# Epilogue of a fused three-layer recurrent MLP: first-layer blocks released in two steps, variance and PSUM layout rearranged, pipeline shortened from twelve slots to eight

A Trainium2 kernel in raw Bass, reviewed for correctness before it was run.

## The reference

~~~python
import numpy as np
import jax
import jax.numpy as jnp
def _softmax(x, axis=-1):
    return jax.nn.softmax(x, axis=axis)
def _gelu(x):
    return jax.nn.gelu(x, approximate=True)
def _silu(x):
    return jax.nn.silu(x)
def _sigmoid(x):
    return jax.nn.sigmoid(x)
def _layernorm(x, axis=-1, eps=1e-05):
    m = jnp.mean(x, axis=axis, keepdims=True)
    v = jnp.var(x, axis=axis, keepdims=True)
    return (x - m) / jnp.sqrt(v + eps)
def _scatter_add(tgt, idx, src, axis=0):
    return tgt.at[idx].add(src)
def _segment_sum(src, seg, n):
    return jax.ops.segment_sum(src, seg, n)
kernel_name = 'mk_rec_standalone_d1_rec_r8_47949d'
def setup_inputs(seed: int=0):
    np.random.seed(seed)
    _w = jnp.asarray
    def _rec_inputs():
        import jax
        import jax.numpy as jnp
        _rk = jax.random.key(seed)
        r_x = jax.random.uniform(jax.random.fold_in(_rk, 1), (1024, 10240), jnp.float32, 0.0, 1)
        return r_x
    r_x = _rec_inputs()
    def _L0_rec_setup():
        import jax, jax.numpy as jnp
        import numpy as np
        F = 5120
        def leaky_relu(x):
            return jnp.maximum(0.05 * x, x)
        def layer_norm(x):
            mu = jnp.mean(x, axis=-1, keepdims=True)
            sigma = jnp.sqrt(jnp.mean((x - mu) ** 2, axis=-1, keepdims=True))
            return (x - mu) / sigma
        key = jax.random.key(seed)
        k_x, k1, k2, k3, k4 = jax.random.split(key, 5)
        B = 256
        x = jax.random.uniform(k_x, (B, 2 * F), dtype=jnp.float32)
        W1 = jax.random.normal(k1, (256, F), dtype=jnp.float32) * 0.01
        W2 = jax.random.normal(k2, (64, 256), dtype=jnp.float32) * 0.05
        W3 = jax.random.normal(k3, (8, 128), dtype=jnp.float32) * 0.1
        W4 = jax.random.normal(k4, (1, 8), dtype=jnp.float32) * 0.3
        return {'x': x, 'W1': W1, 'W2': W2, 'W3': W3, 'W4': W4}
    _L0_rec_all = _L0_rec_setup()
    _L0_rec_in = {k: v for k, v in _L0_rec_all.items() if k in ('W1', 'W2', 'W3', 'W4')}
    del _L0_rec_all
    return {'r_x': r_x, 'L0_rec_W1': _L0_rec_in['W1'], 'L0_rec_W2': _L0_rec_in['W2'], 'L0_rec_W3': _L0_rec_in['W3'], 'L0_rec_W4': _L0_rec_in['W4']}
def reference(r_x, L0_rec_W1, L0_rec_W2, L0_rec_W3, L0_rec_W4):
    import jax
    import jax.numpy as jnp
    def _L0_rec_ref(x, W1, W2, W3, W4):
        import jax, jax.numpy as jnp
        import numpy as np
        F = 5120
        def leaky_relu(x):
            return jnp.maximum(0.05 * x, x)
        def layer_norm(x):
            mu = jnp.mean(x, axis=-1, keepdims=True)
            sigma = jnp.sqrt(jnp.mean((x - mu) ** 2, axis=-1, keepdims=True))
            return (x - mu) / sigma
        x = x.reshape(-1, 2 * F)
        x1, x2 = (x[:, :F], x[:, F:])
        h1 = leaky_relu(layer_norm(x1 @ W1.T))
        h2 = leaky_relu(layer_norm(x2 @ W1.T))
        h1 = leaky_relu(layer_norm(h1 @ W2.T))
        h2 = leaky_relu(layer_norm(h2 @ W2.T))
        h = jnp.concatenate([h1, h2], axis=-1)
        h = leaky_relu(layer_norm(h @ W3.T))
        return h @ W4.T
    y = _L0_rec_ref(r_x, L0_rec_W1, L0_rec_W2, L0_rec_W3, L0_rec_W4)
    return y
_drawn_inputs = setup_inputs
def setup_inputs(seed=0):
    import zlib
    import numpy as np
    out = dict(_drawn_inputs(seed))
    spreads = {}
    factors = {}
    for name, (base, spread) in spreads.items():
        noise = np.random.default_rng([zlib.crc32(name.encode()), seed]).standard_normal(out[name].shape)
        drawn = base * np.exp(spread * noise) if base else spread * noise
        out[name] = jnp.asarray(drawn.astype(out[name].dtype))
    for name, factor in factors.items():
        out[name] = (out[name] * factor).astype(out[name].dtype)
    return out
~~~

## The kernel before

This version passed the check below.

~~~python
from contextlib import ExitStack
import concourse.bass as bass
from concourse import mybir
ALU = mybir.AluOpType
ACT = mybir.ActivationFunctionType
AX = mybir.AxisListType
F32 = mybir.dt.float32
F32R = mybir.dt.float32r
P = 128
F = 5120
N1, N2, N3 = 256, 64, 8
ROWS = 1024
CHUNKS = F // P
UC = 2
UNITS = CHUNKS // UC
RING = 4
ROUNDS = UNITS // RING
GR = 256
GROUPS = ROWS // GR
T = GR // P
GC = 2 * GR
TILES = ROWS // P
M = N1 // P
J = 2 * T
LEAK = 0.05
WARM_UP = 8
EPI = 12
def rec_kernel(nc, x, w1, w2, w3, w4, out):
    with ExitStack() as ctx:
        def sb(name, shape, dt=F32):
            return ctx.enter_context(nc.sbuf_tensor(name, shape, dt))
        def ps(name, shape):
            return ctx.enter_context(nc.psum_tensor(name, shape, F32))
        def sem(name):
            return ctx.enter_context(nc.semaphore(name))
        x_raw = sb("x_raw", [P, RING, UC * GC])
        x_hi = sb("x_hi", [P, RING, UC * GC], F32R)
        x_lo = sb("x_lo", [P, RING, UC * GC], F32R)
        w_raw = sb("w_raw", [P, UNITS, UC * N1])
        w_mean = sb("w_mean", [P, UNITS, UC])
        w_sum = sb("w_sum", [P, RING])
        unused = sb("unused", [P, N1])
        w_hi = sb("w_hi", [P, RING, UC * N1], F32R)
        w_lo = sb("w_lo", [P, RING, UC * N1], F32R)
        w2_raw = sb("w2_raw", [P, M, N2])
        w2_sb = sb("w2_sb", [P, 2, M, 2 * N2])
        w3_sb = sb("w3_sb", [P, 2 * N3])
        w2_mean = sb("w2_mean", [P, M])
        w3_mean = sb("w3_mean", [P, 2])
        w4_sb = sb("w4_sb", [P, T, N3])
        ones = sb("ones", [P, 1])
        half_ones = sb("half_ones", [P, 2])
        zeros = sb("zeros", [P, GC], mybir.dt.bfloat16)
        h1_fm = sb("h1_fm", [P, M, GC])
        a1_fm = sb("a1_fm", [P, M, GC])
        sq1_fm = sb("sq1_fm", [P, M, GC])
        sq1_sum = sb("sq1_sum", [P, GC])
        h2_fm = sb("h2_fm", [P, T, P])
        a2_fm = sb("a2_fm", [P, T, P])
        sq2_fm = sb("sq2_fm", [P, T, P])
        part3 = sb("part3", [P, T, 2, N3])
        half3 = sb("half3", [P, T, 2, N3])
        h3 = sb("h3", [P, T, N3])
        a3 = sb("a3", [P, T, N3])
        weighted = sb("weighted", [P, T, N3])
        y_sum = sb("y_sum", [P, T])
        y = sb("y", [P, TILES])
        sq3 = sb("sq3", [P, T, N3])
        var = [sb(f"var{k}", [P, n]) for k, n in enumerate((J, J, T), 1)]
        inv = [sb(f"inv{k}", [P, n]) for k, n in enumerate((J, J, T), 1)]
        var1_inverse = sb("var1_inverse", [P, J])
        minus_half = sb("minus_half", [P, J])
        acc = ps("acc", [P, 2, M, GC])
        h2_ps = ps("h2_ps", [P, T, GC])
        h3_bank = ps("h3_bank", [P, GC])
        var_bank = ps("var_bank", [P, GC])
        h3_ps = h3_bank[:, 0:T * 2 * N3].rearrange("p (t h n) -> p t h n", t=T, h=2)
        var1_ps = var_bank[:, 0:J]
        var2_ps = var_bank[:, J:2 * J]
        x_landed = [sem(f"x_landed{s}") for s in range(RING)]
        w_landed = [sem(f"w_landed{s}") for s in range(RING)]
        first_w_landed = sem("first_w_landed")
        first_x_landed = sem("first_x_landed")
        small_landed = sem("small_landed")
        w_mean_step = sem("w_mean_step")
        w23_centred = sem("w23_centred")
        zeros_ready = sem("zeros_ready")
        w2_zeroed = sem("w2_zeroed")
        half_ready = sem("half_ready")
        ones_ready = sem("ones_ready")
        first_mean = sem("first_mean")
        first_sum = sem("first_sum")
        w_summed = sem("w_summed")
        mean_a_ready = sem("mean_a_ready")
        mean_b_ready = sem("mean_b_ready")
        first_hi = sem("first_hi")
        first_lo = sem("first_lo")
        hi_ready = sem("hi_ready")
        lo_ready = sem("lo_ready")
        multiplied = sem("multiplied")
        h1_copied = [sem(f"h1_copied{t}") for t in range(T)]
        a1_ready = sem("a1_ready")
        h1_squared = sem("h1_squared")
        sq1_summed = sem("sq1_summed")
        h2_summed = sem("h2_summed")
        h2_copied = sem("h2_copied")
        h2_squared = sem("h2_squared")
        a2_ready = sem("a2_ready")
        h3_summed = sem("h3_summed")
        var1_summed = sem("var1_summed")
        var1_inverted = sem("var1_inverted")
        var2_summed = sem("var2_summed")
        var_ready = [sem(f"var{k}_ready") for k in (1, 2, 3)]
        inv_ready = [sem(f"inv{k}_ready") for k in (1, 2, 3)]
        y_ready = sem("y_ready")
        dve_step = sem("dve_step")
        y_stored = sem("y_stored")
        block = ctx.enter_context(nc.Block())
        @block.sync
        def _(sp):
            def load(g, r, s, first=False):
                u = r * RING + s
                if not first:
                    sp.wait_ge(lo_ready, g * UNITS + (r - 1) * RING + s + 1)
                if g is 0:
                    sp.dma_start(w_raw[:, bass.ds(u, 1), :],
                                 w1[bass.ds(u, 1)].rearrange("a p n -> p a n")).then_inc(w_landed[s], 16)
                sp.dma_start(x_raw[:, s, :],
                             x[g, bass.ds(u, 1)].rearrange("a p n -> p (a n)")).then_inc(x_landed[s], 16)
            sp.dma_start(w_raw[:, 0, 0:N1], w1[0, :, 0:N1]).then_inc(first_w_landed, 16)
            sp.dma_start(x_raw[:, 0, 0:GC], x[0, 0, :, 0:GC]).then_inc(first_x_landed, 16)
            sp.dma_start(w_raw[:, 0, N1:], w1[0, :, N1:]).then_inc(w_landed[0], 16)
            sp.dma_start(x_raw[:, 0, GC:], x[0, 0, :, GC:]).then_inc(x_landed[0], 16)
            for s in range(1, RING):
                load(0, 0, s, first=True)
            with sp.Fori(1, ROUNDS) as r:
                for s in range(RING):
                    load(0, r, s)
            sp.dma_start(w2_raw[:], w2).then_inc(small_landed, 16)
            sp.dma_start(w3_sb[:], w3).then_inc(small_landed, 16)
            sp.dma_start(w4_sb[:], w4.rearrange("(o t) n -> o t n", o=1).broadcast_to([P, T, N3]))\
                .then_inc(small_landed, 16)
            with sp.Fori(1, GROUPS) as g:
                with sp.Fori(0, ROUNDS) as r:
                    for s in range(RING):
                        load(g, r, s)
            sp.wait_ge(y_ready, GROUPS)
            sp.dma_start(out, y[:]).then_inc(y_stored, 16)
            sp.wait_ge(y_stored, 16)
        @block.gpsimd
        def _(pool):
            pool.memset(zeros[:], 0.0).then_inc(zeros_ready, 1)
            pool.memset(w2_sb[:], 0.0).then_inc(w2_zeroed, 1)
            pool.memset(minus_half[:], -0.5).then_inc(half_ready, 1)
            pool.memset(half_ones[:], 0.0).then_inc(half_ready, 1)
            pool.memset(ones[:], 1.0).then_inc(ones_ready, 1)
            pool.wait_ge(half_ready, 2)
            for h in range(2):
                pool.wait_ge(ones_ready, h + 1)
                pool.memset(half_ones[h * N2:(h + 1) * N2, h:h + 1], 1.0).then_inc(ones_ready, 1)
            def invert(e, layer):
                n = (J, J, T)[layer]
                pool.wait_ge(var_ready[layer], e + 1)
                pool.tensor_tensor(inv[layer][:], var[layer][:], minus_half[:, 0:n], ALU.pow)\
                    .then_inc(inv_ready[layer], 1)
            with pool.Fori(0, GROUPS) as e:
                for layer in range(3):
                    invert(e, layer)
        @block.scalar
        def _(act):
            def centre_w(u, s, c):
                return act.activation(w_hi[:, s, c * N1:(c + 1) * N1], w_raw[:, u, c * N1:(c + 1) * N1],
                                      ACT.Identity, bias=w_mean[:, u, c:c + 1], scale=1.0)
            def split_hi(g, r, s):
                u = r * RING + s
                if g is 0:
                    act.wait_ge(w_landed[s], 16 * (r + 1))
                    act.activation(unused[:], w_raw[:, u, N1:], ACT.Copy, scale=-1.0 / N1,
                                   accum_out=w_mean[:, u, 1:2]).then_inc(mean_b_ready, 1)
                act.wait_ge(x_landed[s], 16 * (g * ROUNDS + r + 1))
                if not (g is 0 and r is 0):
                    act.wait_ge(multiplied, g * UNITS + (r - 1) * RING + s + 1)
                act.copy(x_hi[:, s, :], x_raw[:, s, :])
                if g is 0:
                    act.wait_ge(mean_a_ready, u)
                    act.wait_ge(mean_b_ready, u)
                centre_w(u, s, 0)
                centre_w(u, s, 1).then_inc(hi_ready, 1)
            def copy_h1(e):
                act.wait_ge(multiplied, (e + 1) * UNITS)
                for t in range(T):
                    cols = slice(t * 2 * P, (t + 1) * 2 * P)
                    act.copy(h1_fm[:, 0, cols], acc[:, e % 2, 0, cols]).then_inc(h1_copied[t], 1)
            def square_h1(e):
                for t in range(T):
                    act.wait_ge(h1_copied[t], 2 * (e + 1))
                    cols = slice(t * 2 * P, (t + 1) * 2 * P)
                    act.activation(sq1_fm[:, :, cols], h1_fm[:, :, cols], ACT.Square, scale=N1 ** -0.5)\
                        .then_inc(h1_squared, 1)
            def copy_h2(e):
                for t in range(T):
                    act.wait_ge(h2_summed, T * e + t + 1)
                    act.copy(h2_fm[:, t, :], h2_ps[:, t, 0:P]).then_inc(h2_copied, 1)
                    act.activation(sq2_fm[:, t, :], h2_ps[:, t, 0:P], ACT.Square, scale=N2 ** -0.5)\
                        .then_inc(h2_squared, 1)
            def stages(e, n):
                if n == 2:
                    copy_h1(e)
                    square_h1(e)
                if n == 3:
                    copy_h2(e)
            act.wait_ge(first_mean, 1)
            centre_w(0, 0, 0)
            act.wait_ge(first_x_landed, 16)
            act.copy(x_hi[:, 0, 0:GC], x_raw[:, 0, 0:GC]).then_inc(first_hi, 1)
            act.wait_ge(first_mean, 2)
            centre_w(0, 0, 1)
            act.wait_ge(x_landed[0], 16)
            act.copy(x_hi[:, 0, GC:], x_raw[:, 0, GC:]).then_inc(hi_ready, 1)
            for s in range(1, RING):
                split_hi(0, 0, s)
            with act.Fori(1, ROUNDS) as r:
                for s in range(RING):
                    split_hi(0, r, s)
            with act.Fori(1, GROUPS) as g:
                for n in range(EPI):
                    split_hi(g, n // RING, n % RING)
                    stages(g - 1, n)
                with act.Fori(EPI // RING, ROUNDS) as r:
                    for s in range(RING):
                        split_hi(g, r, s)
            for n in range(EPI):
                stages(GROUPS - 1, n)
        @block.vector
        def _(dve):
            STEPS = 7
            taken = [0]
            def step(e, ins):
                taken[0] += 1
                ins.then_inc(dve_step, 1)
                dve.wait_ge(dve_step, STEPS * e + taken[0])
            def low_w(u, s, c):
                cols = slice(c * N1, (c + 1) * N1)
                return dve.scalar_tensor_tensor(out=w_lo[:, s, cols], in0=w_raw[:, u, cols],
                                                scalar=w_mean[:, u, c:c + 1], in1=w_hi[:, s, cols].bitcast(F32),
                                                op0=ALU.add, op1=ALU.subtract)
            def split_lo(g, r, s, next_unit=None):
                u = r * RING + s
                if next_unit:
                    r1, s1 = next_unit
                    u1 = r1 * RING + s1
                    dve.wait_ge(w_landed[s1], 16 * (r1 + 1))
                    dve.tensor_reduce(w_sum[:, s1:s1 + 1], w_raw[:, u1, 0:N1], AX.X, ALU.add).then_inc(w_summed, 1)
                dve.wait_ge(hi_ready, g * UNITS + u + 1)
                low_w(u, s, 0)
                low_w(u, s, 1)
                if next_unit:
                    dve.wait_ge(w_summed, u1)
                    dve.tensor_scalar(w_mean[:, u1, 0:1], w_sum[:, s1:s1 + 1], -1.0 / N1, None, ALU.mult)\
                        .then_inc(mean_a_ready, 1)
                dve.tensor_tensor(x_lo[:, s, :], x_raw[:, s, :], x_hi[:, s, :].bitcast(F32),
                                  ALU.subtract).then_inc(lo_ready, 1)
            def copy_h1(e):
                dve.wait_ge(multiplied, (e + 1) * UNITS)
                for t in range(T):
                    cols = slice(t * 2 * P, (t + 1) * 2 * P)
                    dve.tensor_copy(h1_fm[:, 1, cols], acc[:, e % 2, 1, cols]).then_inc(h1_copied[t], 1)
            def leaky(x):
                return dve.scalar_tensor_tensor(out=x, in0=x, scalar=LEAK, in1=x, op0=ALU.mult, op1=ALU.max)
            def leak1(e):
                for t in range(T):
                    dve.wait_ge(h1_copied[t], 2 * (e + 1))
                    cols = slice(t * 2 * P, (t + 1) * 2 * P)
                    h = h1_fm[:, :, cols]
                    dve.scalar_tensor_tensor(out=a1_fm[:, :, cols], in0=h, scalar=LEAK, in1=h,
                                             op0=ALU.mult, op1=ALU.max).then_inc(a1_ready, 1)
            def sum_squares1(e):
                for t in range(T):
                    dve.wait_ge(h1_squared, T * e + t + 1)
                    cols = slice(t * 2 * P, (t + 1) * 2 * P)
                    dve.tensor_tensor(sq1_sum[:, cols], sq1_fm[:, 0, cols], sq1_fm[:, 1, cols], ALU.add)\
                        .then_inc(sq1_summed, 1)
            def variance1(e):
                dve.wait_ge(var1_summed, e + 1)
                dve.tensor_copy(var[0][:], var1_ps).then_inc(var_ready[0], 1)
                dve.wait_ge(var_ready[0], e + 1)
                dve.reciprocal(var1_inverse[:], var[0][:]).then_inc(var1_inverted, 1)
            def leak2(e):
                for t in range(T):
                    dve.wait_ge(h2_copied, T * e + t + 1)
                    dve.scalar_tensor_tensor(out=a2_fm[:, t, :], in0=h2_fm[:, t, :], scalar=LEAK,
                                             in1=h2_fm[:, t, :], op0=ALU.mult, op1=ALU.max).then_inc(a2_ready, 1)
            def variance2(e):
                dve.wait_ge(var2_summed, e + 1)
                dve.wait_ge(var1_inverted, e + 1)
                dve.tensor_tensor(var[1][:], var2_ps, var1_inverse[:], ALU.mult).then_inc(var_ready[1], 1)
            def layer3(e):
                def each(inv_j):
                    return inv_j[:].rearrange("p (t h o) -> p t h o", h=2, o=1).broadcast_to([P, T, 2, N3])
                dve.wait_ge(inv_ready[0], e + 1)
                dve.wait_ge(h3_summed, e + 1)
                step(e, dve.tensor_tensor(part3[:], h3_ps, each(inv[0]), ALU.mult))
                dve.wait_ge(inv_ready[1], e + 1)
                step(e, dve.tensor_tensor(half3[:], part3[:], each(inv[1]), ALU.mult))
                step(e, dve.tensor_tensor(h3[:], half3[:, :, 0, :], half3[:, :, 1, :], ALU.add))
                step(e, dve.scalar_tensor_tensor(out=sq3[:], in0=h3[:], scalar=1.0 / N3, in1=h3[:],
                                                 op0=ALU.mult, op1=ALU.mult))
                dve.tensor_reduce(var[2][:], sq3[:], AX.X, ALU.add).then_inc(var_ready[2], 1)
                step(e, dve.scalar_tensor_tensor(out=a3[:], in0=h3[:], scalar=LEAK, in1=h3[:],
                                                 op0=ALU.mult, op1=ALU.max))
                step(e, dve.tensor_tensor(weighted[:], a3[:], w4_sb[:], ALU.mult))
                step(e, dve.tensor_reduce(y_sum[:], weighted[:], AX.X, ALU.add))
                dve.wait_ge(inv_ready[2], e + 1)
                dve.tensor_tensor(y[:, bass.ds(e * T, T)], y_sum[:], inv[2][:], ALU.mult).then_inc(y_ready, 1)
            def stages(e, n):
                if n == 0:
                    taken[0] = 0
                if n == 2:
                    copy_h1(e)
                    leak1(e)
                    sum_squares1(e)
                if n == 5:
                    variance1(e)
                if n == 4:
                    leak2(e)
                if n == 6:
                    variance2(e)
                if n == 8:
                    layer3(e)
                    assert taken[0] == STEPS, taken[0]
            for c, landed in ((0, first_w_landed), (1, w_landed[0])):
                dve.wait_ge(landed, 16)
                dve.tensor_reduce(w_sum[:, c:c + 1], w_raw[:, 0, c * N1:(c + 1) * N1], AX.X, ALU.add)\
                    .then_inc(first_sum, 1)
                dve.wait_ge(first_sum, c + 1)
                dve.tensor_scalar(w_mean[:, 0, c:c + 1], w_sum[:, c:c + 1], -1.0 / N1, None, ALU.mult)\
                    .then_inc(first_mean, 1)
            dve.wait_ge(first_mean, 2)
            dve.wait_ge(first_hi, 1)
            low_w(0, 0, 0)
            dve.tensor_tensor(x_lo[:, 0, 0:GC], x_raw[:, 0, 0:GC], x_hi[:, 0, 0:GC].bitcast(F32),
                              ALU.subtract).then_inc(first_lo, 1)
            dve.wait_ge(w_landed[1], 16)
            dve.tensor_reduce(w_sum[:, 1:2], w_raw[:, 1, 0:N1], AX.X, ALU.add).then_inc(w_summed, 1)
            dve.wait_ge(hi_ready, 1)
            low_w(0, 0, 1)
            dve.wait_ge(w_summed, 1)
            dve.tensor_scalar(w_mean[:, 1, 0:1], w_sum[:, 1:2], -1.0 / N1, None, ALU.mult).then_inc(mean_a_ready, 1)
            dve.tensor_tensor(x_lo[:, 0, GC:], x_raw[:, 0, GC:], x_hi[:, 0, GC:].bitcast(F32),
                              ALU.subtract).then_inc(lo_ready, 1)
            for s in range(1, RING):
                split_lo(0, 0, s, ((s + 1) // RING, (s + 1) % RING))
            with dve.Fori(1, ROUNDS - 1) as r:
                for s in range(RING):
                    split_lo(0, r, s, (r + (s + 1) // RING, (s + 1) % RING))
            for s in range(RING):
                split_lo(0, ROUNDS - 1, s, (ROUNDS - 1, s + 1) if s + 1 < RING else None)
            dve.wait_ge(small_landed, 48)
            dve.wait_ge(w2_zeroed, 1)
            w3_blocks = w3_sb[:].rearrange("p (h n) -> p h n", h=2)
            dve.tensor_reduce(w2_mean[:], w2_raw[:], AX.X, ALU.add)
            dve.tensor_reduce(w3_mean[:], w3_blocks, AX.X, ALU.add).then_inc(w_mean_step, 1)
            dve.wait_ge(w_mean_step, 1)
            dve.tensor_scalar(w2_mean[:], w2_mean[:], 1.0 / N2, None, ALU.mult)
            dve.tensor_scalar(w3_mean[:], w3_mean[:], 1.0 / N3, None, ALU.mult).then_inc(w_mean_step, 1)
            dve.wait_ge(w_mean_step, 2)
            for h in range(2):
                for m in range(M):
                    dve.tensor_scalar(w2_sb[:, h, m, h * N2:(h + 1) * N2], w2_raw[:, m, :], w2_mean[:, m:m + 1],
                                      None, ALU.subtract)
            for k in range(2):
                ins = dve.tensor_scalar(w3_blocks[:, k, :], w3_blocks[:, k, :], w3_mean[:, k:k + 1], None,
                                        ALU.subtract)
            ins.then_inc(w23_centred, 1)
            with dve.Fori(1, GROUPS) as g:
                for n in range(EPI):
                    split_lo(g, n // RING, n % RING)
                    stages(g - 1, n)
                with dve.Fori(EPI // RING, ROUNDS) as r:
                    for s in range(RING):
                        split_lo(g, r, s)
            for n in range(EPI):
                stages(GROUPS - 1, n)
        @block.tensor
        def _(pe):
            def multiply(g, s, chunks, hi, lo, start=False):
                wh = w_hi[:, s, :].rearrange("p (c m n) -> p c m n", c=UC, m=M)
                wl = w_lo[:, s, :].rearrange("p (c m n) -> p c m n", c=UC, m=M)
                xh = x_hi[:, s, :].rearrange("p (c n) -> p c n", c=UC)
                xl = x_lo[:, s, :].rearrange("p (c n) -> p c n", c=UC)
                pe.wait_ge(*hi)
                for c in chunks:
                    for m in range(M):
                        pe.matmul(acc[:, g % 2, m, :], wh[:, c, m, :], xh[:, c, :],
                                  start=(start and c == 0), stop=False, skip_group_check=True)
                pe.wait_ge(*lo)
                for c in chunks:
                    for m in range(M):
                        pe.matmul(acc[:, g % 2, m, :], wh[:, c, m, :], xl[:, c, :],
                                  start=False, stop=False, skip_group_check=True)
                        ins = pe.matmul(acc[:, g % 2, m, :], wl[:, c, m, :], xh[:, c, :],
                                        start=False, stop=True, skip_group_check=True)
                return ins
            def unit(g, r, s, start=False):
                n = g * UNITS + r * RING + s + 1
                multiply(g, s, range(UC), (hi_ready, n), (lo_ready, n), start).then_inc(multiplied, 1)
            def layer2(e):
                for t in range(T):
                    pe.wait_ge(a1_ready, T * e + t + 1)
                    for h in range(2):
                        j = 2 * t + h
                        for m in range(M):
                            ins = pe.matmul(h2_ps[:, t, 0:P], w2_sb[:, h, m, :], a1_fm[:, m, j * P:(j + 1) * P],
                                            start=(h == 0 and m == 0), stop=(h == 1 and m == M - 1))
                    ins.then_inc(h2_summed, 1)
            def sum_variance1(e):
                for t in range(T):
                    pe.wait_ge(sq1_summed, T * e + t + 1)
                    for j in range(2 * t, 2 * t + 2):
                        ins = pe.matmul(var1_ps[:, j:j + 1], sq1_sum[:, j * P:(j + 1) * P], ones[:],
                                        start=True, stop=True)
                ins.then_inc(var1_summed, 1)
            def sum_variance2(e):
                pe.wait_ge(var_ready[0], e + 1)
                for t in range(T):
                    pe.wait_ge(h2_squared, T * e + t + 1)
                    ins = pe.matmul(var2_ps[:, 2 * t:2 * t + 2], sq2_fm[:, t, :], half_ones[:],
                                    start=True, stop=True)
                ins.then_inc(var2_summed, 1)
            def layer3(e):
                for t in range(T):
                    pe.wait_ge(a2_ready, T * e + t + 1)
                    ins = pe.matmul(h3_ps[:, t].rearrange("p h n -> p (h n)"), a2_fm[:, t, :], w3_sb[:],
                                    start=True, stop=True)
                ins.then_inc(h3_summed, 1)
            def stages(e, n):
                if n == 1:
                    layer2(e)
                    sum_variance1(e)
                if n == 4:
                    sum_variance2(e)
                    layer3(e)
            pe.wait_ge(zeros_ready, 1)
            for _ in range(WARM_UP):
                pe.matmul(h2_ps[:, 0, :], zeros[:, 0:P], zeros[:], start=True, stop=True)
            multiply(0, 0, [0], (first_hi, 1), (first_lo, 1), start=True)
            multiply(0, 0, [1], (hi_ready, 1), (lo_ready, 1)).then_inc(multiplied, 1)
            for s in range(1, RING):
                unit(0, 0, s)
            with pe.Fori(1, ROUNDS) as r:
                for s in range(RING):
                    unit(0, r, s)
            pe.wait_ge(ones_ready, 3)
            pe.wait_ge(w23_centred, 1)
            with pe.Fori(1, GROUPS) as g:
                for n in range(EPI):
                    unit(g, n // RING, n % RING, start=(n == 0))
                    stages(g - 1, n)
                with pe.Fori(EPI // RING, ROUNDS) as r:
                    for s in range(RING):
                        unit(g, r, s)
            for n in range(EPI):
                stages(GROUPS - 1, n)
def kernel(r_x, L0_rec_W1, L0_rec_W2, L0_rec_W3, L0_rec_W4):
    import numpy as np
    import concourse.bacc as bacc
    from concourse.bass_utils import run_bass_kernel_spmd
    x = np.asarray(r_x).reshape(P, GROUPS, T, 2, UNITS, UC, P)
    x = np.ascontiguousarray(x.transpose(1, 4, 6, 5, 2, 3, 0)).reshape(GROUPS, UNITS, P, UC * GC)
    w1 = np.asarray(L0_rec_W1).reshape(N1, UNITS, UC, P)
    w1 = np.ascontiguousarray(w1.transpose(1, 3, 2, 0)).reshape(UNITS, P, UC * N1)
    w2 = np.ascontiguousarray(np.asarray(L0_rec_W2).reshape(N2, M, P).transpose(2, 1, 0))
    w3 = np.zeros((2, N2, 2, N3), np.asarray(L0_rec_W3).dtype)
    for h in range(2):
        w3[h, :, h, :] = np.asarray(L0_rec_W3)[:, h * N2:(h + 1) * N2].T
    w3 = w3.reshape(P, 2 * N3)
    w4 = np.ascontiguousarray(np.concatenate([np.asarray(L0_rec_W4)] * T))
    nc = bacc.Bacc("TRN2", target_bir_lowering=False, num_devices=1)
    arrays = {"x": x, "w1": w1, "w2": w2, "w3": w3, "w4": w4}
    args = [nc.dram_tensor(n, a.shape, mybir.dt.from_np(a.dtype), kind="ExternalInput").ap() for n, a in arrays.items()]
    out = nc.dram_tensor("out", (P, TILES), F32, kind="ExternalOutput").ap()
    rec_kernel(nc, *args, out)
    r = run_bass_kernel_spmd(nc, [arrays], core_ids=[0])
    return np.asarray(r.results[0]["out"]).reshape(ROWS, 1)
~~~

## The change

The change shortens the chain that follows each group's first-layer matmuls. In the last round the tensor engine finishes output block 0 before block 1, so ScalarE can copy and square block 0 while block 1 is still being multiplied, and layer 2 starts on the first half early. The variances of layers 1 and 2 are multiplied together so that one power of -0.5 replaces two, and the layer-1 variance moves into the layer-3 bank so that the layer-2 variance has a bank of its own. The epilogue then fits in eight units instead of twelve.

~~~diff
--- before.py
+++ after.py
@@ -23,9 +23,9 @@
 M = N1 // P
 J = 2 * T
 LEAK = 0.05
 WARM_UP = 8
-EPI = 12
+EPI = 8
 def rec_kernel(nc, x, w1, w2, w3, w4, out):
     with ExitStack() as ctx:
         def sb(name, shape, dt=F32):
             return ctx.enter_context(nc.sbuf_tensor(name, shape, dt))
@@ -57,27 +57,30 @@
         sq1_sum = sb("sq1_sum", [P, GC])
         h2_fm = sb("h2_fm", [P, T, P])
         a2_fm = sb("a2_fm", [P, T, P])
         sq2_fm = sb("sq2_fm", [P, T, P])
-        part3 = sb("part3", [P, T, 2, N3])
         half3 = sb("half3", [P, T, 2, N3])
         h3 = sb("h3", [P, T, N3])
         a3 = sb("a3", [P, T, N3])
         weighted = sb("weighted", [P, T, N3])
         y_sum = sb("y_sum", [P, T])
         y = sb("y", [P, TILES])
         sq3 = sb("sq3", [P, T, N3])
-        var = [sb(f"var{k}", [P, n]) for k, n in enumerate((J, J, T), 1)]
-        inv = [sb(f"inv{k}", [P, n]) for k, n in enumerate((J, J, T), 1)]
+        var1 = sb("var1", [P, J])
+        var2 = sb("var2", [P, J])
+        var12 = sb("var12", [P, J])
+        inv12 = sb("inv12", [P, J])
+        var3 = sb("var3", [P, T])
+        inv3 = sb("inv3", [P, T])
         var1_inverse = sb("var1_inverse", [P, J])
         minus_half = sb("minus_half", [P, J])
         acc = ps("acc", [P, 2, M, GC])
         h2_ps = ps("h2_ps", [P, T, GC])
         h3_bank = ps("h3_bank", [P, GC])
-        var_bank = ps("var_bank", [P, GC])
+        var2_bank = ps("var2_bank", [P, GC])
         h3_ps = h3_bank[:, 0:T * 2 * N3].rearrange("p (t h n) -> p t h n", t=T, h=2)
-        var1_ps = var_bank[:, 0:J]
-        var2_ps = var_bank[:, J:2 * J]
+        var1_ps = h3_bank[:, T * 2 * N3:T * 2 * N3 + J]
+        var2_ps = var2_bank[:, 0:J]
         x_landed = [sem(f"x_landed{s}") for s in range(RING)]
         w_landed = [sem(f"w_landed{s}") for s in range(RING)]
         first_w_landed = sem("first_w_landed")
         first_x_landed = sem("first_x_landed")
@@ -97,25 +100,32 @@
         first_lo = sem("first_lo")
         hi_ready = sem("hi_ready")
         lo_ready = sem("lo_ready")
         multiplied = sem("multiplied")
-        h1_copied = [sem(f"h1_copied{t}") for t in range(T)]
+        block0_multiplied = sem("block0_multiplied")
+        h1_copied = sem("h1_copied")
+        h1_squared = sem("h1_squared")
         a1_ready = sem("a1_ready")
-        h1_squared = sem("h1_squared")
         sq1_summed = sem("sq1_summed")
         h2_summed = sem("h2_summed")
         h2_copied = sem("h2_copied")
         h2_squared = sem("h2_squared")
         a2_ready = sem("a2_ready")
         h3_summed = sem("h3_summed")
         var1_summed = sem("var1_summed")
+        var1_copied = sem("var1_copied")
         var1_inverted = sem("var1_inverted")
         var2_summed = sem("var2_summed")
-        var_ready = [sem(f"var{k}_ready") for k in (1, 2, 3)]
-        inv_ready = [sem(f"inv{k}_ready") for k in (1, 2, 3)]
+        var2_ready = sem("var2_ready")
+        var12_ready = sem("var12_ready")
+        inv12_ready = sem("inv12_ready")
+        var3_ready = sem("var3_ready")
+        inv3_ready = sem("inv3_ready")
         y_ready = sem("y_ready")
         dve_step = sem("dve_step")
         y_stored = sem("y_stored")
+        H1_PARTS = [(0, 0, GC)] + [(1, t * 2 * P, (t + 1) * 2 * P) for t in range(T)]
+        PARTS = len(H1_PARTS)
         block = ctx.enter_context(nc.Block())
         @block.sync
         def _(sp):
             def load(g, r, s, first=False):
@@ -157,16 +167,13 @@
             pool.wait_ge(half_ready, 2)
             for h in range(2):
                 pool.wait_ge(ones_ready, h + 1)
                 pool.memset(half_ones[h * N2:(h + 1) * N2, h:h + 1], 1.0).then_inc(ones_ready, 1)
-            def invert(e, layer):
-                n = (J, J, T)[layer]
-                pool.wait_ge(var_ready[layer], e + 1)
-                pool.tensor_tensor(inv[layer][:], var[layer][:], minus_half[:, 0:n], ALU.pow)\
-                    .then_inc(inv_ready[layer], 1)
             with pool.Fori(0, GROUPS) as e:
-                for layer in range(3):
-                    invert(e, layer)
+                pool.wait_ge(var12_ready, e + 1)
+                pool.tensor_tensor(inv12[:], var12[:], minus_half[:], ALU.pow).then_inc(inv12_ready, 1)
+                pool.wait_ge(var3_ready, e + 1)
+                pool.tensor_tensor(inv3[:], var3[:], minus_half[:, 0:T], ALU.pow).then_inc(inv3_ready, 1)
         @block.scalar
         def _(act):
             def centre_w(u, s, c):
                 return act.activation(w_hi[:, s, c * N1:(c + 1) * N1], w_raw[:, u, c * N1:(c + 1) * N1],
@@ -185,29 +192,34 @@
                     act.wait_ge(mean_a_ready, u)
                     act.wait_ge(mean_b_ready, u)
                 centre_w(u, s, 0)
                 centre_w(u, s, 1).then_inc(hi_ready, 1)
-            def copy_h1(e):
-                act.wait_ge(multiplied, (e + 1) * UNITS)
-                for t in range(T):
-                    cols = slice(t * 2 * P, (t + 1) * 2 * P)
-                    act.copy(h1_fm[:, 0, cols], acc[:, e % 2, 0, cols]).then_inc(h1_copied[t], 1)
-            def square_h1(e):
-                for t in range(T):
-                    act.wait_ge(h1_copied[t], 2 * (e + 1))
-                    cols = slice(t * 2 * P, (t + 1) * 2 * P)
-                    act.activation(sq1_fm[:, :, cols], h1_fm[:, :, cols], ACT.Square, scale=N1 ** -0.5)\
+            def copy_h1(e, parts):
+                for k in parts:
+                    if k == 0:
+                        act.wait_ge(block0_multiplied, e + 1)
+                    else:
+                        act.wait_ge(multiplied, (e + 1) * UNITS)
+                    m, a, b = H1_PARTS[k]
+                    act.copy(h1_fm[:, m, a:b], acc[:, e % 2, m, a:b]).then_inc(h1_copied, 1)
+            def square_h1(e, parts):
+                for k in parts:
+                    act.wait_ge(h1_copied, PARTS * e + k + 1)
+                    m, a, b = H1_PARTS[k]
+                    act.activation(sq1_fm[:, m, a:b], h1_fm[:, m, a:b], ACT.Square, scale=N1 ** -0.5)\
                         .then_inc(h1_squared, 1)
             def copy_h2(e):
                 for t in range(T):
                     act.wait_ge(h2_summed, T * e + t + 1)
                     act.copy(h2_fm[:, t, :], h2_ps[:, t, 0:P]).then_inc(h2_copied, 1)
                     act.activation(sq2_fm[:, t, :], h2_ps[:, t, 0:P], ACT.Square, scale=N2 ** -0.5)\
                         .then_inc(h2_squared, 1)
             def stages(e, n):
-                if n == 2:
-                    copy_h1(e)
-                    square_h1(e)
+                if n == 1:
+                    copy_h1(e, [0])
+                    square_h1(e, [0])
+                    copy_h1(e, range(1, PARTS))
+                    square_h1(e, range(1, PARTS))
                 if n == 3:
                     copy_h2(e)
             act.wait_ge(first_mean, 1)
             centre_w(0, 0, 0)
@@ -232,9 +244,9 @@
             for n in range(EPI):
                 stages(GROUPS - 1, n)
         @block.vector
         def _(dve):
-            STEPS = 7
+            STEPS = 6
             taken = [0]
             def step(e, ins):
                 taken[0] += 1
                 ins.then_inc(dve_step, 1)
@@ -259,74 +271,61 @@
                     dve.tensor_scalar(w_mean[:, u1, 0:1], w_sum[:, s1:s1 + 1], -1.0 / N1, None, ALU.mult)\
                         .then_inc(mean_a_ready, 1)
                 dve.tensor_tensor(x_lo[:, s, :], x_raw[:, s, :], x_hi[:, s, :].bitcast(F32),
                                   ALU.subtract).then_inc(lo_ready, 1)
-            def copy_h1(e):
-                dve.wait_ge(multiplied, (e + 1) * UNITS)
-                for t in range(T):
-                    cols = slice(t * 2 * P, (t + 1) * 2 * P)
-                    dve.tensor_copy(h1_fm[:, 1, cols], acc[:, e % 2, 1, cols]).then_inc(h1_copied[t], 1)
-            def leaky(x):
-                return dve.scalar_tensor_tensor(out=x, in0=x, scalar=LEAK, in1=x, op0=ALU.mult, op1=ALU.max)
+            def leaky(out, x):
+                return dve.scalar_tensor_tensor(out=out, in0=x, scalar=LEAK, in1=x, op0=ALU.mult, op1=ALU.max)
             def leak1(e):
-                for t in range(T):
-                    dve.wait_ge(h1_copied[t], 2 * (e + 1))
-                    cols = slice(t * 2 * P, (t + 1) * 2 * P)
-                    h = h1_fm[:, :, cols]
-                    dve.scalar_tensor_tensor(out=a1_fm[:, :, cols], in0=h, scalar=LEAK, in1=h,
-                                             op0=ALU.mult, op1=ALU.max).then_inc(a1_ready, 1)
+                for k, (m, a, b) in enumerate(H1_PARTS):
+                    dve.wait_ge(h1_copied, PARTS * e + k + 1)
+                    leaky(a1_fm[:, m, a:b], h1_fm[:, m, a:b]).then_inc(a1_ready, 1)
             def sum_squares1(e):
-                for t in range(T):
-                    dve.wait_ge(h1_squared, T * e + t + 1)
-                    cols = slice(t * 2 * P, (t + 1) * 2 * P)
-                    dve.tensor_tensor(sq1_sum[:, cols], sq1_fm[:, 0, cols], sq1_fm[:, 1, cols], ALU.add)\
+                for k in range(1, PARTS):
+                    dve.wait_ge(h1_squared, PARTS * e + k + 1)
+                    _, a, b = H1_PARTS[k]
+                    dve.tensor_tensor(sq1_sum[:, a:b], sq1_fm[:, 0, a:b], sq1_fm[:, 1, a:b], ALU.add)\
                         .then_inc(sq1_summed, 1)
             def variance1(e):
                 dve.wait_ge(var1_summed, e + 1)
-                dve.tensor_copy(var[0][:], var1_ps).then_inc(var_ready[0], 1)
-                dve.wait_ge(var_ready[0], e + 1)
-                dve.reciprocal(var1_inverse[:], var[0][:]).then_inc(var1_inverted, 1)
+                dve.reciprocal(var1_inverse[:], var1_ps).then_inc(var1_inverted, 1)
+                dve.tensor_copy(var1[:], var1_ps).then_inc(var1_copied, 1)
             def leak2(e):
                 for t in range(T):
                     dve.wait_ge(h2_copied, T * e + t + 1)
-                    dve.scalar_tensor_tensor(out=a2_fm[:, t, :], in0=h2_fm[:, t, :], scalar=LEAK,
-                                             in1=h2_fm[:, t, :], op0=ALU.mult, op1=ALU.max).then_inc(a2_ready, 1)
+                    leaky(a2_fm[:, t, :], h2_fm[:, t, :]).then_inc(a2_ready, 1)
             def variance2(e):
                 dve.wait_ge(var2_summed, e + 1)
                 dve.wait_ge(var1_inverted, e + 1)
-                dve.tensor_tensor(var[1][:], var2_ps, var1_inverse[:], ALU.mult).then_inc(var_ready[1], 1)
+                dve.tensor_tensor(var2[:], var2_ps, var1_inverse[:], ALU.mult).then_inc(var2_ready, 1)
+                dve.wait_ge(var2_ready, e + 1)
+                dve.wait_ge(var1_copied, e + 1)
+                dve.tensor_tensor(var12[:], var2[:], var1[:], ALU.mult).then_inc(var12_ready, 1)
             def layer3(e):
-                def each(inv_j):
-                    return inv_j[:].rearrange("p (t h o) -> p t h o", h=2, o=1).broadcast_to([P, T, 2, N3])
-                dve.wait_ge(inv_ready[0], e + 1)
+                dve.wait_ge(inv12_ready, e + 1)
                 dve.wait_ge(h3_summed, e + 1)
-                step(e, dve.tensor_tensor(part3[:], h3_ps, each(inv[0]), ALU.mult))
-                dve.wait_ge(inv_ready[1], e + 1)
-                step(e, dve.tensor_tensor(half3[:], part3[:], each(inv[1]), ALU.mult))
+                each_inv12 = inv12[:].rearrange("p (t h o) -> p t h o", h=2, o=1).broadcast_to([P, T, 2, N3])
+                step(e, dve.tensor_tensor(half3[:], h3_ps, each_inv12, ALU.mult))
                 step(e, dve.tensor_tensor(h3[:], half3[:, :, 0, :], half3[:, :, 1, :], ALU.add))
                 step(e, dve.scalar_tensor_tensor(out=sq3[:], in0=h3[:], scalar=1.0 / N3, in1=h3[:],
                                                  op0=ALU.mult, op1=ALU.mult))
-                dve.tensor_reduce(var[2][:], sq3[:], AX.X, ALU.add).then_inc(var_ready[2], 1)
-                step(e, dve.scalar_tensor_tensor(out=a3[:], in0=h3[:], scalar=LEAK, in1=h3[:],
-                                                 op0=ALU.mult, op1=ALU.max))
+                dve.tensor_reduce(var3[:], sq3[:], AX.X, ALU.add).then_inc(var3_ready, 1)
+                step(e, leaky(a3[:], h3[:]))
                 step(e, dve.tensor_tensor(weighted[:], a3[:], w4_sb[:], ALU.mult))
                 step(e, dve.tensor_reduce(y_sum[:], weighted[:], AX.X, ALU.add))
-                dve.wait_ge(inv_ready[2], e + 1)
-                dve.tensor_tensor(y[:, bass.ds(e * T, T)], y_sum[:], inv[2][:], ALU.mult).then_inc(y_ready, 1)
+                dve.wait_ge(inv3_ready, e + 1)
+                dve.tensor_tensor(y[:, bass.ds(e * T, T)], y_sum[:], inv3[:], ALU.mult).then_inc(y_ready, 1)
             def stages(e, n):
                 if n == 0:
                     taken[0] = 0
-                if n == 2:
-                    copy_h1(e)
+                if n == 1:
                     leak1(e)
                     sum_squares1(e)
-                if n == 5:
-                    variance1(e)
                 if n == 4:
                     leak2(e)
-                if n == 6:
+                    variance1(e)
+                if n == 5:
                     variance2(e)
-                if n == 8:
+                if n == 7:
                     layer3(e)
                     assert taken[0] == STEPS, taken[0]
             for c, landed in ((0, first_w_landed), (1, w_landed[0])):
                 dve.wait_ge(landed, 16)
@@ -382,53 +381,68 @@
             for n in range(EPI):
                 stages(GROUPS - 1, n)
         @block.tensor
         def _(pe):
-            def multiply(g, s, chunks, hi, lo, start=False):
+            def multiply(g, s, chunks, hi, lo, blocks=range(M), start=False):
                 wh = w_hi[:, s, :].rearrange("p (c m n) -> p c m n", c=UC, m=M)
                 wl = w_lo[:, s, :].rearrange("p (c m n) -> p c m n", c=UC, m=M)
                 xh = x_hi[:, s, :].rearrange("p (c n) -> p c n", c=UC)
                 xl = x_lo[:, s, :].rearrange("p (c n) -> p c n", c=UC)
                 pe.wait_ge(*hi)
                 for c in chunks:
-                    for m in range(M):
+                    for m in blocks:
                         pe.matmul(acc[:, g % 2, m, :], wh[:, c, m, :], xh[:, c, :],
                                   start=(start and c == 0), stop=False, skip_group_check=True)
                 pe.wait_ge(*lo)
                 for c in chunks:
-                    for m in range(M):
+                    for m in blocks:
                         pe.matmul(acc[:, g % 2, m, :], wh[:, c, m, :], xl[:, c, :],
                                   start=False, stop=False, skip_group_check=True)
                         ins = pe.matmul(acc[:, g % 2, m, :], wl[:, c, m, :], xh[:, c, :],
                                         start=False, stop=True, skip_group_check=True)
                 return ins
+            def parts_ready(g, r, s):
+                n = g * UNITS + r * RING + s + 1
+                return (hi_ready, n), (lo_ready, n)
             def unit(g, r, s, start=False):
-                n = g * UNITS + r * RING + s + 1
-                multiply(g, s, range(UC), (hi_ready, n), (lo_ready, n), start).then_inc(multiplied, 1)
+                multiply(g, s, range(UC), *parts_ready(g, r, s), start=start).then_inc(multiplied, 1)
+            def last_round(g):
+                r = ROUNDS - 1
+                for s in range(RING - 2):
+                    unit(g, r, s)
+                for s in (RING - 2, RING - 1):
+                    ins = multiply(g, s, range(UC), *parts_ready(g, r, s), blocks=[0])
+                ins.then_inc(block0_multiplied, 1)
+                for s in (RING - 2, RING - 1):
+                    multiply(g, s, range(UC), *parts_ready(g, r, s), blocks=[1]).then_inc(multiplied, 1)
             def layer2(e):
-                for t in range(T):
-                    pe.wait_ge(a1_ready, T * e + t + 1)
+                def add(t, m):
                     for h in range(2):
                         j = 2 * t + h
-                        for m in range(M):
-                            ins = pe.matmul(h2_ps[:, t, 0:P], w2_sb[:, h, m, :], a1_fm[:, m, j * P:(j + 1) * P],
-                                            start=(h == 0 and m == 0), stop=(h == 1 and m == M - 1))
-                    ins.then_inc(h2_summed, 1)
+                        ins = pe.matmul(h2_ps[:, t, 0:P], w2_sb[:, h, m, :], a1_fm[:, m, j * P:(j + 1) * P],
+                                        start=(h == 0 and m == 0), stop=(h == 1 and m == M - 1))
+                    return ins
+                pe.wait_ge(a1_ready, PARTS * e + 1)
+                for t in range(T):
+                    add(t, 0)
+                for t in range(T):
+                    pe.wait_ge(a1_ready, PARTS * e + t + 2)
+                    add(t, 1).then_inc(h2_summed, 1)
             def sum_variance1(e):
                 for t in range(T):
                     pe.wait_ge(sq1_summed, T * e + t + 1)
                     for j in range(2 * t, 2 * t + 2):
                         ins = pe.matmul(var1_ps[:, j:j + 1], sq1_sum[:, j * P:(j + 1) * P], ones[:],
                                         start=True, stop=True)
                 ins.then_inc(var1_summed, 1)
             def sum_variance2(e):
-                pe.wait_ge(var_ready[0], e + 1)
                 for t in range(T):
                     pe.wait_ge(h2_squared, T * e + t + 1)
                     ins = pe.matmul(var2_ps[:, 2 * t:2 * t + 2], sq2_fm[:, t, :], half_ones[:],
                                     start=True, stop=True)
                 ins.then_inc(var2_summed, 1)
             def layer3(e):
+                pe.wait_ge(var1_copied, e + 1)
                 for t in range(T):
                     pe.wait_ge(a2_ready, T * e + t + 1)
                     ins = pe.matmul(h3_ps[:, t].rearrange("p h n -> p (h n)"), a2_fm[:, t, :], w3_sb[:],
                                     start=True, stop=True)
@@ -446,20 +460,22 @@
             multiply(0, 0, [0], (first_hi, 1), (first_lo, 1), start=True)
             multiply(0, 0, [1], (hi_ready, 1), (lo_ready, 1)).then_inc(multiplied, 1)
             for s in range(1, RING):
                 unit(0, 0, s)
-            with pe.Fori(1, ROUNDS) as r:
+            with pe.Fori(1, ROUNDS - 1) as r:
                 for s in range(RING):
                     unit(0, r, s)
+            last_round(0)
             pe.wait_ge(ones_ready, 3)
             pe.wait_ge(w23_centred, 1)
             with pe.Fori(1, GROUPS) as g:
                 for n in range(EPI):
                     unit(g, n // RING, n % RING, start=(n == 0))
                     stages(g - 1, n)
-                with pe.Fori(EPI // RING, ROUNDS) as r:
+                with pe.Fori(EPI // RING, ROUNDS - 1) as r:
                     for s in range(RING):
                         unit(g, r, s)
+                last_round(g)
             for n in range(EPI):
                 stages(GROUPS - 1, n)
 def kernel(r_x, L0_rec_W1, L0_rec_W2, L0_rec_W3, L0_rec_W4):
     import numpy as np
~~~

## The check

The check is the build for the chip, then a run in the instruction-level simulator with its race detector on. The run must end, and the outputs must be finite and agree with the reference within bounds. The ways it can end:

A. it passes
B. a data race: two accesses to the same memory (SBUF, PSUM or DRAM) that nothing orders, a PSUM bank conflict among them
C. a semaphore race: a wait that different increments can meet, or an increment or clear that is not ordered with a wait and can change what the wait sees
D. deadlock or hang: instructions wait on each other for ever, whether the build finds the cycle, the simulator stops, or the run times out
E. NaN or inf turns up in an output or on the way
F. wrong values: finite, but they differ from the reference by more than the check allows
G. a read of memory that was never written or still holds another tile's data, or an access out of bounds
H. the build refuses the kernel: no space, an operand or instruction that the hardware rules do not allow, or a check of the builder such as low-precision accumulation
I. the chip stops the program with an error

## The review, before the run

Constants: UNITS 20, RING 4, ROUNDS 5, GROUPS 4, T 2, M 2, J 4, PARTS 3, EPI 8.

**Trip counts.** For g ≥ 1 the PE runs 8 unrolled units, `Fori(2, 4)`, then `last_round(g)`, which is 8+8+4 = 20. For g = 0 it runs round 0, `Fori(1, 4)` and `last_round(0)`, also 20. ScalarE and VectorE run 8 plus `Fori(2, 5)`. All stages sit at n ≤ 7, so none is lost with EPI = 8.

**Ring slots under `last_round`.** `multiplied` reaches 17 and 18 from the plain units, then 19 and 20 only after block 1 of slots 2 and 3. ScalarE's next write of slot 2 waits for 20(g+1)-4+2+1 = 20g+19, which comes after both blocks have read it. The PE now needs slot 3 before it releases slot 2. `split_hi(g, 4, 3)` needs only `multiplied` ≥ 20g+16, so no cycle forms.

**acc.** ScalarE reads `acc[:, e % 2, 0, ...]` after `block0_multiplied`, while the PE writes block 1. Each [512] fp32 block is a full 2 KiB bank, so the banks differ. The PE reuses this half at g = e+2. By then `layer2(e)` has waited for `a1_ready` 3e+3, which implies all three copies.

**h1_copied, h1_squared, a1_ready.** Each has one incrementing engine and three counts per group. The order of parts (0, 1, 2) is the same in producer and consumer. Layer 2 waits for 3e+1 for block 0 and 3e+t+2 for block 1 columns of tile t, and the slices match. `sum_squares1` at 3e+k+1 covers part 0 as well as part k.

**Reuse of h1_fm, sq1_fm, sq1_sum, a1_fm.** ScalarE starts group e+1 only after `block0_multiplied` e+2. The PE issues that after its `a1_ready` and `sq1_summed` waits of group e. VectorE's writes follow ScalarE's. Ordered.

**h2_ps.** The two tiles' accumulation groups are now open together, but `h2_ps[:, t]` is one bank per t. Start falls on (h 0, m 0) and stop on (h 1, m 1), both still first and last. ScalarE reads bank 0 while the PE finishes bank 1. Reuse is guarded by `h2_squared` in `sum_variance2`.

**h3_bank, the place that deserves the least trust.** `var1_ps` (columns 32–35) now shares a bank with `h3_ps` (0–31).
- The PE writes var1 at n = 1, and VectorE reads it twice at n = 4. The second read signals `var1_copied`, and in-order VectorE covers the reciprocal before it.
- The PE's `layer3` begins with `pe.wait_ge(var1_copied, e + 1)`, so neither a bank collision nor an overwrite can occur.
- The next `sum_variance1` waits for `sq1_summed` of e+1, which VectorE raises after reading `h3_ps` in `layer3(e)`.
- Start flags clear written bits across the bank, not data (Trainium skill, "PSUM — Partial Sum Buffer"), and no group is open across them.

**var2_bank.** Dropping the old `var_ready[0]` wait is safe because the bank is private. The next write follows `a1_ready` of e+1, which VectorE raises after its `variance2(e)` read.

**Deadlock at n = 4.** The PE waits for `var1_copied`. VectorE reaches it after `leak2`, which needs only `h2_copied`, and after `var1_summed`. Both come from the PE's n = 1 work. No cycle.

**Pool handshake.** var12 and inv12 are protected by `inv12_ready` before VectorE moves on, and var3 and inv3 by `inv3_ready`. Each semaphore gets one increment per group. `minus_half` is ready through `half_ready` 2.

**Steps.** half3, h3, sq3, a3, weighted and y_sum make six, matching STEPS = 6 and the assertion. Same-engine reads of var2 and var1 have their own waits.

**Numerics.** var12 = (var2_raw / var1) · var1, so inv12 = var2_raw^-0.5. The old code multiplied var1^-0.5 by (var2_raw/var1)^-0.5, which is the same value. The leaky slope is positively homogeneous, so deferred scaling stays valid.

**Build.** Eight PSUM banks as before, SBUF about the same, and one PSUM operand per VectorE instruction. No GpSimd instruction touches PSUM.

Chances: A 93%, B 2%, C 1%, D 1%, E 0.5%, F 1%, G 0.5%, H 1%, I 0%.

Forecast: A

## The result

The version passed the check.

## Why

The run after the change passed, and so did the version before it. No variant with a part left out is shown, so each slip below is marked "not run".

**h3_bank, now shared by var1 and layer 3.** `var1_ps` takes columns 32 to 35 of the bank whose columns 0 to 31 hold `h3_ps`. At n = 4 VectorE runs `leak2` and then `variance1`. The `a2_ready` increments therefore come before the two reads of `var1_ps`, and those increments alone would let the PE enter the layer-3 matmuls. `pe.wait_ge(var1_copied, e + 1)` closes that gap. The increment sits on the second read, and the reciprocal stands ahead of it in VectorE's in-order stream. Without this wait the PE could write the bank while VectorE reads it: a bank conflict, although the columns differ (not run).

The old code had the same need in another place. Its var1 and var2 shared `var_bank`, and `pe.wait_ge(var_ready[0], e + 1)` stood in `sum_variance2`. The guard moved with the neighbour.

**Early release of block 0.** In `last_round` the increment of `block0_multiplied` is on the `ins` that the loop over both slots leaves behind, so it is slot 3's last block-0 matmul. ScalarE then reads one bank of `acc` while the PE writes the other. Had the increment followed slot 2, the copy could have met slot 3's matmuls in the same bank (not run).

**Ring slots in the last round.** For slots 2 and 3 only the block-1 pass increments `multiplied`, so the group still adds 20. ScalarE's next write to slot 2 waits for 20g + 19, which the block-1 matmuls of that slot provide. An increment after the block-0 pass would have let `w_hi` and `x_hi` be overwritten while block 1 still needed them (not run).

**Two open groups in layer 2.** `add(0, 0)` and `add(1, 0)` both come before either `add(t, 1)`. This works because `h2_ps` is `[P, T, GC]`, which gives each t its own 2 KiB bank. In one shared bank, the start of t = 1 would clear t = 0's written bits, and its next matmul would overwrite the partial sum. The Trainium skill, "PSUM — Partial Sum Buffer", states that rule (the shared-bank form was not run).

**Counts.** `h1_copied` now has ScalarE as its only incrementer, three per group in the order of `H1_PARTS`. A wait for `PARTS * e + k + 1` therefore names one part. If two engines fed this counter, the value would not say which part was done (not run).

**Trips and signature.** The PE runs 8 units, then `Fori(2, 4)` for 8, then 4 in `last_round`: 20. `blocks` was put ahead of `start` in `multiply`, and every call that passes `start` does so by keyword. The old positional `start` in `unit` would have landed in `blocks` (not run).

**Numbers.** `var12` is (var2_raw / var1) · var1, so its power of -0.5 equals the product of the two old factors up to rounding.

The evidence does not settle which of these waits is needed under the simulated timing. It shows only that the whole set is sufficient for this check.

## On a chip

No chip run is shown, and nothing shown measures whether the shorter epilogue is faster. The Trainium skill, "PSUM — Partial Sum Buffer", says that two engines in one bank and quadrant at once raise an error on the chip and can return wrong data, so the bank ordering around `h3_bank` and `acc` would have to hold under real timing too. By the code it rests on semaphores and on in-order engines, not on timing.

## The review in hindsight

The forecast was right. The deciding step was to name `h3_bank` as the place of least trust and close it in both directions: `pe.wait_ge(var1_copied, e + 1)` before the layer-3 write, and `sq1_summed` of the next group after the `h3_ps` read. The slot arithmetic for `last_round` (20g + 19 and 20g + 16) also used real numbers, and they hold when recounted.

There were two thin spots. "Eight PSUM banks as before, SBUF about the same" was stated without a count. The banks are four for `acc`, two for `h2_ps` and one each for `h3_bank` and `var2_bank`. The review also did not trace reuse of `h2_fm`, `sq2_fm` and `a2_fm` in the shortened schedule. They are ordered by the `h2_summed` wait of the next group, since the PE has by then waited on `a2_ready` and `h2_squared` and run its own matmuls that read `sq2_fm` and `a2_fm`. Neither gap changed the forecast.

The review gave the order, `leak2` before `variance1`, in its deadlock paragraph, but did not say that this order is why `layer3` needs the `var1_copied` wait: `a2_ready` alone does not imply that var1 was read. The order is not new, since the old code ran `leak2` at n = 4 and `variance1` at n = 5; what is new is that var1 shares the bank that `layer3` writes.

## What to carry to other kernels

When a small result moves to another PSUM bank, list the bank's new neighbours and check that every access another engine makes to that bank is ordered with the result's own write and reads. Disjoint columns are not enough.
When a loop is split so that one part of the output finishes early, check that the early signal sits on the last instruction feeding that part, and that input slots are released only after the last pass that reads them.
When accumulation groups are interleaved, confirm that each has its own bank, or that no later start can clear an open sum.
